# Splitting the shared-expert groups around the routed slots: two groups in front instead of three, with the Vector stream rearranged to match

A Trainium2 kernel in raw Bass, reviewed for correctness before it was run.

## The reference

~~~python
import numpy as np
import jax
import jax.numpy as jnp
def _softmax(x, axis=-1):
    return jax.nn.softmax(x, axis=axis)
def _gelu(x):
    return jax.nn.gelu(x, approximate=True)
def _silu(x):
    return jax.nn.silu(x)
def _sigmoid(x):
    return jax.nn.sigmoid(x)
def _layernorm(x, axis=-1, eps=1e-05):
    m = jnp.mean(x, axis=axis, keepdims=True)
    v = jnp.var(x, axis=axis, keepdims=True)
    return (x - m) / jnp.sqrt(v + eps)
def _scatter_add(tgt, idx, src, axis=0):
    return tgt.at[idx].add(src)
def _segment_sum(src, seg, n):
    return jax.ops.segment_sum(src, seg, n)
kernel_name = 'mk_xattn_ffn_d1_seqx_r4_2b2fab'
def setup_inputs(seed: int=0):
    np.random.seed(seed)
    _w = jnp.asarray
    def _rec_inputs():
        import jax
        import jax.numpy as jnp
        _rk = jax.random.key(seed)
        x = -0.0002928 + 1 * jax.random.normal(jax.random.fold_in(_rk, 1), (16, 128, 256), jnp.float32)
        _lenS = 128 - jax.random.randint(jax.random.fold_in(_rk, 7), (16,), 0, max(1, 128 // 4) + 1, jnp.int32)
        _lenS2 = 128 - jax.random.randint(jax.random.fold_in(_rk, 8), (16,), 0, max(1, 128 // 4) + 1, jnp.int32)
        _ctx_1024P = jax.random.normal(jax.random.fold_in(_rk, 11), (16, 16, 256), jnp.float32)
        _ctx_1024c = jax.random.dirichlet(jax.random.fold_in(_rk, 511), 0.3 * jnp.ones((16,), jnp.float32), (16, 128))
        _ctx_1024t = jnp.einsum('bsk,bkd->bsd', _ctx_1024c, _ctx_1024P)
        _ctx_1024t = _ctx_1024t * jax.lax.rsqrt(jnp.mean(jnp.square(_ctx_1024t)) + 1e-12) * 0.953939
        ctx_1024 = -1.39393e-06 + 0.999914 * (_ctx_1024t + 0.3 * jax.random.normal(jax.random.fold_in(_rk, 611), (16, 128, 256), jnp.float32))
        _validS = jnp.arange(128)[None, :] < _lenS[:, None]
        _validS2 = jnp.arange(128)[None, :] < _lenS2[:, None]
        _causal = jnp.tril(jnp.ones((128, 128), dtype=bool))
        mask_Bx1x1xS2_ik0 = jnp.where(jnp.broadcast_to(_validS2[:, None, None, :], (16, 1, 1, 128)), 0, 1).astype(jnp.int32)
        mask_1x1xSxS2_ik0 = jnp.where(jnp.broadcast_to(_validS2[0:1, None, None, :], (1, 1, 128, 128)), 0, 1).astype(jnp.int32)
        return (x, ctx_1024, mask_Bx1x1xS2_ik0, mask_1x1xSxS2_ik0)
    x, ctx_1024, mask_Bx1x1xS2_ik0, mask_1x1xSxS2_ik0 = _rec_inputs()
    def _L0_xattn_setup():
        import jax, jax.numpy as jnp
        import numpy as np
        E, H = (256, 16)
        N, S, T = (2, 512, 512)
        key = jax.random.key(seed)
        ks = jax.random.split(key, 8)
        scale = 1.0 / np.sqrt(E)
        q = jax.random.normal(ks[0], (N, S, E), dtype=jnp.float32)
        k = jax.random.normal(ks[1], (N, T, E), dtype=jnp.float32)
        v = jax.random.normal(ks[2], (N, T, E), dtype=jnp.float32)
        pad_mask = jax.random.randint(ks[3], (N, 1, 1, T), 0, 2, dtype=jnp.int32)
        subsq_mask = jnp.tril(jnp.ones((S, T), dtype=jnp.int32))[None, None]
        Wq = jax.random.normal(ks[4], (E, E), dtype=jnp.float32) * scale
        Wk = jax.random.normal(ks[5], (E, E), dtype=jnp.float32) * scale
        Wv = jax.random.normal(ks[6], (E, E), dtype=jnp.float32) * scale
        bq = jnp.zeros((E,), dtype=jnp.float32)
        bk = jnp.zeros((E,), dtype=jnp.float32)
        bv = jnp.zeros((E,), dtype=jnp.float32)
        return {'query': q, 'key': k, 'value': v, 'pad_mask': pad_mask, 'subsq_mask': subsq_mask, 'Wq': Wq, 'bq': bq, 'Wk': Wk, 'bk': bk, 'Wv': Wv, 'bv': bv}
    _L0_xattn_all = _L0_xattn_setup()
    _L0_xattn_in = {k: v for k, v in _L0_xattn_all.items() if k in ('Wq', 'bq', 'Wk', 'bk', 'Wv', 'bv')}
    del _L0_xattn_all
    def _L0_ffn_setup():
        import jax, jax.numpy as jnp
        import numpy as np
        D = 256
        E = 12
        HS = 2 * D
        HR = 3 * D
        TAU = 1.5
        def _geglu(h):
            a, g = jnp.split(h, 2, axis=-1)
            return a * jax.nn.gelu(g, approximate=False)
        key = jax.random.key(seed)
        ks = jax.random.split(key, 12)
        def xavier(k, shape):
            fan_in, fan_out = (shape[-2], shape[-1])
            lim = jnp.sqrt(6.0 / (fan_in + fan_out))
            return jax.random.uniform(k, shape, jnp.float32, -lim, lim)
        x = jax.random.normal(ks[0], (2, 256, D), jnp.float32)
        Ws1 = xavier(ks[1], (D, 2 * HS))
        bs1 = jnp.zeros((2 * HS,), jnp.float32)
        Ws2 = xavier(ks[2], (HS, D))
        bs2 = jnp.zeros((D,), jnp.float32)
        We1 = xavier(ks[3], (E, D, 2 * HR))
        be1 = jnp.zeros((E, 2 * HR), jnp.float32)
        We2 = xavier(ks[4], (E, HR, D))
        be2 = jnp.zeros((E, D), jnp.float32)
        Wr = xavier(ks[5], (D, E))
        br = jnp.zeros((E,), jnp.float32)
        return {'x': x, 'Ws1': Ws1, 'bs1': bs1, 'Ws2': Ws2, 'bs2': bs2, 'We1': We1, 'be1': be1, 'We2': We2, 'be2': be2, 'Wr': Wr, 'br': br}
    _L0_ffn_all = _L0_ffn_setup()
    _L0_ffn_in = {k: v for k, v in _L0_ffn_all.items() if k in ('Ws1', 'bs1', 'Ws2', 'bs2', 'We1', 'be1', 'We2', 'be2', 'Wr', 'br')}
    del _L0_ffn_all
    return {'x': x, 'ctx_1024': ctx_1024, 'mask_Bx1x1xS2_ik0': mask_Bx1x1xS2_ik0, 'mask_1x1xSxS2_ik0': mask_1x1xSxS2_ik0, 'L0_xattn_Wq': _L0_xattn_in['Wq'], 'L0_xattn_bq': _L0_xattn_in['bq'], 'L0_xattn_Wk': _L0_xattn_in['Wk'], 'L0_xattn_bk': _L0_xattn_in['bk'], 'L0_xattn_Wv': _L0_xattn_in['Wv'], 'L0_xattn_bv': _L0_xattn_in['bv'], 'L0_ffn_Ws1': _L0_ffn_in['Ws1'], 'L0_ffn_bs1': _L0_ffn_in['bs1'], 'L0_ffn_Ws2': _L0_ffn_in['Ws2'], 'L0_ffn_bs2': _L0_ffn_in['bs2'], 'L0_ffn_We1': _L0_ffn_in['We1'], 'L0_ffn_be1': _L0_ffn_in['be1'], 'L0_ffn_We2': _L0_ffn_in['We2'], 'L0_ffn_be2': _L0_ffn_in['be2'], 'L0_ffn_Wr': _L0_ffn_in['Wr'], 'L0_ffn_br': _L0_ffn_in['br']}
def reference(x, ctx_1024, mask_Bx1x1xS2_ik0, mask_1x1xSxS2_ik0, L0_xattn_Wq, L0_xattn_bq, L0_xattn_Wk, L0_xattn_bk, L0_xattn_Wv, L0_xattn_bv, L0_ffn_Ws1, L0_ffn_bs1, L0_ffn_Ws2, L0_ffn_bs2, L0_ffn_We1, L0_ffn_be1, L0_ffn_We2, L0_ffn_be2, L0_ffn_Wr, L0_ffn_br):
    import jax
    import jax.numpy as jnp
    def _L0_xattn_ref(query, key, value, pad_mask, subsq_mask, Wq, bq, Wk, bk, Wv, bv):
        import jax, jax.numpy as jnp
        import numpy as np
        E, H = (256, 16)
        N, S, T = (2, 512, 512)
        n, s, e = query.shape
        t = value.shape[1]
        d = e // H
        q = (query @ Wq.T + bq).reshape(n, s, H, d).transpose(0, 2, 1, 3)
        k = (key @ Wk.T + bk).reshape(n, t, H, d).transpose(0, 2, 1, 3)
        v = (value @ Wv.T + bv).reshape(n, t, H, d).transpose(0, 2, 1, 3)
        att = jnp.einsum('bhsd,bhtd->bhst', q, k) / jnp.sqrt(jnp.float32(d))
        att = jnp.where(pad_mask == 0, jnp.float32(-1000000000.0), att)
        att = jnp.where(subsq_mask == 0, jnp.float32(-1000000000.0), att)
        prob = jax.nn.softmax(att, axis=-1)
        out = jnp.einsum('bhst,bhtd->bhsd', prob, v)
        return out.transpose(0, 2, 1, 3).reshape(n, s, e)
    def _L0_ffn_ref(x, Ws1, bs1, Ws2, bs2, We1, be1, We2, be2, Wr, br):
        import jax, jax.numpy as jnp
        import numpy as np
        D = 256
        E = 12
        HS = 2 * D
        HR = 3 * D
        TAU = 1.5
        def _geglu(h):
            a, g = jnp.split(h, 2, axis=-1)
            return a * jax.nn.gelu(g, approximate=False)
        B, T, Dm = x.shape
        xf = x.reshape(-1, Dm)
        ys = _geglu(xf @ Ws1 + bs1) @ Ws2 + bs2
        logits = (xf @ Wr + br) / TAU
        top_val, top_idx = jax.lax.top_k(logits, 2)
        top_w = jax.nn.softmax(top_val, axis=-1)
        onehot = jax.nn.one_hot(top_idx, E, dtype=x.dtype)
        w = jnp.einsum('nke,nk->ne', onehot, top_w)
        h = jnp.einsum('nd,edh->enh', xf, We1) + be1[:, None, :]
        act = _geglu(h)
        yE = jnp.einsum('enh,ehd->end', act, We2) + be2[:, None, :]
        yr = jnp.einsum('end,ne->nd', yE, w)
        return (ys + yr).reshape(B, T, Dm)
    x = x + _L0_xattn_ref(_layernorm(x, axis=-1), ctx_1024, ctx_1024, mask_Bx1x1xS2_ik0, mask_1x1xSxS2_ik0, L0_xattn_Wq, L0_xattn_bq, L0_xattn_Wk, L0_xattn_bk, L0_xattn_Wv, L0_xattn_bv)
    x = x + _L0_ffn_ref(_layernorm(x, axis=-1), L0_ffn_Ws1, L0_ffn_bs1, L0_ffn_Ws2, L0_ffn_bs2, L0_ffn_We1, L0_ffn_be1, L0_ffn_We2, L0_ffn_be2, L0_ffn_Wr, L0_ffn_br)
    return x
_drawn_inputs = setup_inputs
def setup_inputs(seed=0):
    import zlib
    import numpy as np
    out = dict(_drawn_inputs(seed))
    spreads = {'L0_xattn_bq': (0.0, 0.1),
     'L0_xattn_bk': (0.0, 0.1),
     'L0_xattn_bv': (0.0, 0.1),
     'L0_ffn_bs1': (0.0, 0.1),
     'L0_ffn_bs2': (0.0, 0.1),
     'L0_ffn_be1': (0.0, 0.1),
     'L0_ffn_be2': (0.0, 0.1),
     'L0_ffn_br': (0.0, 0.1)}
    factors = {}
    for name, (base, spread) in spreads.items():
        noise = np.random.default_rng([zlib.crc32(name.encode()), seed]).standard_normal(out[name].shape)
        drawn = base * np.exp(spread * noise) if base else spread * noise
        out[name] = jnp.asarray(drawn.astype(out[name].dtype))
    for name, factor in factors.items():
        out[name] = (out[name] * factor).astype(out[name].dtype)
    return out
~~~

## The kernel before

This version passed the check below.

Parts that the change does not touch are left out, as marked.

~~~python
import math
import concourse.bass as bass
from concourse import mybir
P = 128
B, S, D = 16, 128, 256
H, HD = 16, 16
N = B * S
PAIRS = B // 2
E = 12
HR, HS = 3 * D, 2 * D
KC = D // P
TAU = 1.5
EPS = 1e-5
FILL = -1e30
TILES = N // P
SLOTS = (2 * N + (P - 1) * E + (E - 2)) // P
RING = 3
W1R, W2R = KC * 2 * HR, (HR // P) * D
W1S, W2S = KC * 2 * HS, (HS // P) * D
SLOT_W = 2 * (W1R + W2R)
VW = 2 * HD
BIAS_W = 2 * HR + D
ROWS = E + 4
SHARED_ROW, V_ROW, K_ROW, Q_ROW = E, E + 1, E + 2, E + 3
C_ID = 0
C_EVEN = P
C_ODD = C_EVEN + 1
C_LOB = C_ODD + 1
C_ROW = C_LOB + 1
C_RANK = C_ROW + 1
C_PART = C_RANK + E
C_STEP = C_PART + 1
C_REGION = C_STEP + E - 1
C_ALL = C_REGION + E
C_UP = C_ALL
REGION = N
REGIONS = E + 1
def build(nc, x_d, ctx_d, pad_d, sub_d, wq_d, wk_d, wv_d, bias_d, bst_d, tab_d, ws1_d, ws2_d, w1_d,
# ... lines 39 to 41 left out
    ALU, ACT, AX = mybir.AluOpType, mybir.ActivationFunctionType, mybir.AxisListType
    vec, act, pool, pe_ = nc.vector, nc.scalar, nc.gpsimd, nc.tensor
    rows_in = nc.dram_tensor("rows_in", (REGIONS * REGION, D), f32, kind="Internal").ap()
    rows_out = nc.dram_tensor("rows_out", (SLOTS * P, D), f32, kind="Internal").ap()
# ... lines 46 to 167 left out
    base_e = put("base_e", [P, E], f32, ub)
    euler = put("euler", [P, TILES], f32, ub)
    rden = put("rden", [P, H], f32, ub)
    ones_e = put("ones_e", [P, E], f32, [offset_of["rden"]])
    w_part = put("w_part", [P, TILES], f32, ub)
    minus = put("minus", [P, TILES], f32, ub)
    nmax = put("nmax", [P, 4, 2], f32, ub)
    assert ub[0] <= nc.sbuf_top, ub[0] - nc.sbuf_top
    rt = [offset_of["c_raw"] + size([P, KC, 256], f32)]
    pick1 = put("pick1", [P, TILES, E], f32, rt)
    pick2 = put("pick2", [P, TILES, E], f32, rt)
    chosen = put("chosen", [P, TILES, E], bf16, rt)
    before_b = put("before_b", [P, 2, E], bf16, rt)
    before_f = put("before_f", [P, E], f32, rt)
    assert rt[0] <= offset_of["xgh"]
    rt = [offset_of["up_bias"] + BIAS_W * 4]
    eq = put("eq", [P, TILES, E], f32, rt)
    cnt_i = put("cnt_i", [P, E], i32, rt)
    cnt_s = put("cnt_s", [P, E], i32, rt)
    tiles_e = put("tiles_e", [P, E], f32, rt)
    cum_e = put("cum_e", [P, E], f32, rt)
    assert rt[0] <= offset_of["mask_b"]
    rt = [offset_of["mask_b"]]
    past = put("past", [P, 3, E - 1], f32, rt)
    assert rt[0] <= offset_of["up_bias"] + 2 * BIAS_W * 4
    ga = [ring_at + SLOT_W * 4]
    gath = put("gath", [P, TILES, 2, D], f32, ga)
    ident = const[:, C_ID:C_ID + P]
    ps_s = nc.alloc_psum_tensor("ps_s", [P, 4, 512], f32)
    ps_t = nc.alloc_psum_tensor("ps_t", [P, 2, 512], f32)
    ps_o = nc.alloc_psum_tensor("ps_o", [P, 512], f32)
    ps_x = nc.alloc_psum_tensor("ps_x", [P, 512], f32)
    step_bank = [ps_x[:, :], ps_t[:, 1, :]]
    sum_bank = [ps_t[:, 0, 0:D], ps_o[:, 0:D]]
    hid_bank = [ps_t[:, 0, 0:D], ps_t[:, 1, 0:D], ps_s[:, 3, 0:D]]
    def sem(name):
        return nc.alloc_semaphore(name)
    ident_in, const_in, x_in, x_next_in, x_third_in, x_rest_in, ctx_in, ctx_next_in, wq_in, wk_in, wv_in = map(sem, (
        "ident_in", "const_in", "x_in", "x_next_in", "x_third_in", "x_rest_in", "ctx_in", "ctx_next_in",
        "wq_in", "wk_in", "wv_in"))
    bias_in, mask_in, pad_rest_in, zero_out, shared_in = map(sem, (
        "bias_in", "mask_in", "pad_rest_in", "zero_out", "shared_in"))
    masks_ready, wk_hi, wq_hi, wv_hi, wk_lo, wq_lo, wv_lo = map(sem, (
        "masks_ready", "wk_hi", "wq_hi", "wv_hi", "wk_lo", "wq_lo", "wv_lo"))
    bias_cut_done, bias_ready, cut_ready, c_hi, c_split = map(sem, (
        "bias_cut_done", "bias_ready", "cut_ready", "c_hi", "c_split"))
    scores_ready, shifted, maxed, exp_done, pt_ready, pt_copied, pv_done, normed = map(sem, (
        "scores_ready", "shifted", "maxed", "exp_done", "pt_ready", "pt_copied", "pv_done", "normed"))
    ot_copied, ot_ready = sem("ot_copied"), sem("ot_ready")
    added, idents_ready, setup_ready = sem("added"), sem("idents_ready"), sem("setup_ready")
    router_in, upper_in = sem("router_in"), sem("upper_in")
    v_ones = sem("v_ones")
    xb_ready, xb_hi, xb_free, ln1_var, ln1_rs, ln2_var, ln2_rs, xn1_ready, xn2_ready, xn2_saved = map(sem, (
        "xb_ready", "xb_hi", "xb_free", "ln1_var", "ln1_rs", "ln2_var", "ln2_rs", "xn1_ready",
        "xn2_ready", "xn2_saved"))
    vstep, nstep, ln1_bn, pstep, pstep2, pconv = map(sem, (
        "vstep", "nstep", "ln1_bn", "pstep", "pstep2", "pconv"))
    zero_ready = sem("zero_ready")
    chosen_ready, ranks_ready, tables_ready, rows_ready, scattered, ex_ready, gap_ready = map(sem, (
        "chosen_ready", "ranks_ready", "tables_ready", "rows_ready", "scattered", "ex_ready", "gap_ready"))
    out_rows_ready = sem("out_rows_ready")
    slots_ready, rows_spread = sem("slots_ready"), sem("rows_spread")
    weights_ready, wstep = sem("weights_ready"), sem("wstep")
    xt_ready, xt_hi, xt_lo = map(sem, ("xt_ready", "xt_hi", "xt_lo"))
    xrow_in = [sem("xrow_in0"), sem("xrow_in1")]
    y_out = [sem("y_out0"), sem("y_out1")]
    up_ready = [sem(f"up_ready{i}") for i in range(3)]
    up_copied = [sem(f"up_copied{i}") for i in range(3)]
    first_bias_in, up_bias_in = sem("first_bias_in"), sem("up_bias_in")
    gelu_done = [sem(f"gelu_done{i}") for i in range(3)]
    hid_done = [sem(f"hid_done{i}") for i in range(3)]
    ht_ready = [sem(f"ht_ready{i}") for i in range(3)]
    ht_hi = [sem(f"ht_hi{i}") for i in range(3)]
    ht_lo = [sem(f"ht_lo{i}") for i in range(3)]
    y_ready, y_done, shared_bias_in = map(sem, (
        "y_ready", "y_done", "shared_bias_in"))
    y_half = sem("y_half")
    xg_ready, xg_hi, xg_lo, chunk_up, gated, hidden, hidden_hi, hidden_lo, down_done, sums_ready, sums_done = map(sem, (
        "xg_ready", "xg_hi", "xg_lo", "chunk_up", "gated", "hidden", "hidden_hi", "hidden_lo",
        "down_done", "sums_ready", "sums_done"))
    raw1_in, raw2_in, conv_hi, converted = map(sem, ("raw1_in", "raw2_in", "conv_hi", "converted"))
    gathered = [sem(f"gathered{t}") for t in range(TILES)]
    combined, stored = sem("combined"), sem("stored")
    HI = ["k", "q", "xT"]
    FIRST = ["xT", "k", "q", "v"]
    HI_FIRST = [s for s in FIRST if s in HI]
    first_bank = [ps_s[:, 0, :], ps_x[:, :], ps_s[:, 1, :], ps_t[:, 1, :]]
    def keys_of(km, a):
        return km[:, a, :, :, :].rearrange("p r b t -> p (r b t)")
    MASK_A, MASK_B = 2, 8
    BATCHES = ((0, 8), (8, 12), (12, 16))
    BATCH_OF = {PAIRS - 2: 0, PAIRS - 1: 1}
    def batch_in(p):
        return BATCH_OF.get(p) if isinstance(p, int) else None
    def order(p, first, last):
        if last:
            return ["r", "l", "n"]
        if first:
            return ["xT", "k", "q", "v", "xT"]
        if isinstance(p, int) and p == 1:
            return ["k", "q", "v", "xT"]
        if isinstance(p, int) and p == PAIRS - 2:
            return ["r", "k", "q", "v", "l", "n", "R", "L"]
        return ["r", "k", "q", "v", "l", "xT"]
    def base_of(p, first):
        if first:
            return len(FIRST)
        if isinstance(p, int) and p in (1, PAIRS - 1):
            return len(FIRST) + 5 if p == 1 else base_of(PAIRS - 2, False) + 8
        return 6 * p + len(FIRST) - 3
    def index_of(s, p, first, last, again=False):
        todo = order(p, first, last)
        return base_of(p, first) + (todo.index(s, todo.index(s) + 1) if again else todo.index(s))
    def bank_of(s, p, first, last, again=False):
        return index_of(s, p if isinstance(p, int) else 0, first, last, again) % 2
    def hi_index(s, p, first, again=False):
        if first:
            return len(HI_FIRST) + (["xT", "k", "q", "xT"].index(s, 1 if again else 0))
        return len(HI_FIRST) + 4 + (p - 1) * 3 + HI.index(s)
    def each_pair(eng, body):
        body(0, 0, True, False)
        body(1, 1, False, False)
        with eng.Fori(0, (PAIRS - 4) // 2) as i:
            body(i * 2 + 2, 0, False, False)
            body(i * 2 + 3, 1, False, False)
        body(PAIRS - 2, 0, False, False)
        body(PAIRS - 1, 1, False, True)
    UNITS = 4 * PAIRS
    PIECES = HR // D
    CHUNKS = HS // P
    FRONT_G = 3
    GROUPS = TILES // 2
    FRONT = 2 * FRONT_G
    BACK_PLACE = E % RING
    BACK_CHUNKS = CHUNKS * (GROUPS - FRONT_G)
    def chunk(g, c):
        return CHUNKS * g + c
    def chunk_buf(g, c):
        return chunk(g - FRONT_G if g >= FRONT_G else g, c) % 3
    FILLS, FILL_ROWS = REGIONS, REGION // P
    FILLS_FIRST = FILLS - 2 * (PAIRS - 4)
    OUT_ROWS = E // (PAIRS - 4)
    LAST_R = base_of(PAIRS - 1, False)
    PAIR_STEPS_END = base_of(PAIRS - 1, False) + len(order(PAIRS - 1, False, True))
    block = nc.Block()
    with block:
        @block.sync
        def _(sp):
            def load_ctx(pp):
                sp.dma_start(c_raw[:, :, :], ctx_d[:, bass.ds(pp * 256, 256)].rearrange("(c p) n -> p c n", p=P))\
                    .then_inc(ctx_in, 16)
            load_ctx(0)
            sp.dma_start(x_all[:, 0:2 * D].rearrange("p (t d) -> p t d", d=D),
                         x_d[0:2 * P, :].rearrange("(t p) d -> p t d", p=P)).then_inc(x_in, 16)
            sp.dma_start(wq_raw[:, :, :], wq_d.rearrange("(c p) n -> p c n", p=P)).then_inc(wq_in, 16)
            sp.dma_start(const[:, P:], const_d[:, P:C_ALL]).then_inc(const_in, 16)
            sp.dma_start(sub_b[:, :], sub_d).then_inc(mask_in, 16)
            sp.dma_start(pad_b[:, 0:MASK_A * S], pad_d[0:MASK_A * S].partition_broadcast(P)).then_inc(mask_in, 16)
            sp.dma_start(wv_raw[:, :, :], wv_d.rearrange("(c p) n -> p c n", p=P)).then_inc(wv_in, 16)
            sp.dma_start(bias_raw[:, :], tab_d).then_inc(bias_in, 16)
            sp.dma_start(x_all[:, 2 * D:4 * D].rearrange("p (t d) -> p t d", d=D),
                         x_d[2 * P:4 * P, :].rearrange("(t p) d -> p t d", p=P)).then_inc(x_next_in, 16)
            sp.dma_start(ctx_next[:, :, :], ctx_d[:, 256:512].rearrange("(c p) n -> p c n", p=P)).then_inc(ctx_next_in, 16)
            sp.dma_start(x_all[:, 4 * D:6 * D].rearrange("p (t d) -> p t d", d=D),
                         x_d[4 * P:6 * P, :].rearrange("(t p) d -> p t d", p=P)).then_inc(x_third_in, 16)
            sp.dma_start(pad_b[:, MASK_A * S:], pad_d[MASK_A * S:].partition_broadcast(P)).then_inc(pad_rest_in, 16)
            sp.dma_start(x_all[:, 6 * D:].rearrange("p (t d) -> p t d", d=D),
                         x_d[6 * P:, :].rearrange("(t p) d -> p t d", p=P)).then_inc(x_rest_in, 16)
            sp.dma_start(upper[:, :], const_d[:, C_UP:]).then_inc(upper_in, 16)
            sp.dma_start(wr[:, :, :], wr_d.rearrange("(c p) n -> p c n", p=P)).then_inc(router_in, 16)
            sp.dma_start(br[:, :], br_d.partition_broadcast(P)).then_inc(router_in, 16)
            sp.wait_ge(c_split, 1)
            load_ctx(2)
            sp.wait_ge(wk_lo, 1)
            sp.wait_ge(wq_lo, 1)
            sp.wait_ge(wv_lo, 1)
            sp.dma_start(stage1[:, 0:W1S].rearrange("p (c n) -> p c n", c=KC),
                         ws1_d.rearrange("(c p) n -> p c n", p=P)).then_inc(shared_in, 16)
            sp.dma_start(stage2[:, 0:W2S].rearrange("p (c n) -> p c n", n=D),
                         ws2_d.rearrange("(c p) n -> p c n", p=P)).then_inc(shared_in, 16)
            sp.dma_start(bst[:, :], bst_d).then_inc(shared_bias_in, 16)
            def fill(c):
                sp.dma_start(rows_in[bass.ds(c * FILL_ROWS * P, FILL_ROWS * P), :]
                             .rearrange("(p r) d -> p (r d)", p=P).rearrange("p (r n) -> p r n", n=2 * D),
                             y_row[:, :, :].rearrange("p (o t) d -> p o (t d)", o=1).broadcast_to([P, FILL_ROWS // 2, 2 * D]))\
                    .then_inc(zero_out, 16)
            def fill_out(c):
                sp.dma_start(rows_out[bass.ds(c * OUT_ROWS * P + (SLOTS - E) * P, OUT_ROWS * P), :]
                             .rearrange("(p r) d -> p (r d)", p=P).rearrange("p (r n) -> p r n", n=D),
                             y_row[:, 0:1, :].broadcast_to([P, OUT_ROWS, D])).then_inc(zero_out, 16)
            sp.wait_ge(zero_ready, 1)
            fill(0)
            def save_xn2(q):
                sp.wait_ge(xn2_ready, q + 1)
                sp.dma_start(xn2_all[:, bass.ds(q * 2 * D, 2 * D)], xn2p[:, :, :].rearrange("p t d -> p (t d)")).then_inc(xn2_saved, 16)
            def pair(p, first):
                if first:
                    sp.wait_ge(c_split, 3)
                    load_ctx(3)
                    for c in range(1, FILLS_FIRST):
                        fill(c)
                else:
                    save_xn2(p - 1)
                    sp.wait_ge(c_split, p + 3)
                    load_ctx(p + 3)
                    for k in range(2):
                        fill(p * 2 + (FILLS_FIRST - 2 + k))
                    fill_out(p - 1)
            pair(0, True)
            with sp.Fori(1, PAIRS - 3) as p:
                pair(p, False)
            save_xn2(PAIRS - 4)
            for q in range(PAIRS - 3, PAIRS):
                save_xn2(q)
            def row_of(s):
                return sp.value_load(tab_row[0:1, bass.ds(s, 1)], min_val=0, max_val=(REGIONS * REGION // P - 1) * P)
            def load_slot(s, par):
                row = row_of(s)
                if not (isinstance(s, int) and s < 2):
                    sp.wait_ge(xt_ready, s - 1)
                sp.dma_start(xrow[:, par, :], rows_in[bass.ds(row, P), :]).then_inc(xrow_in[par], 16)
            def store_y(s, par):
                sp.wait_ge(y_done, s + 1)
                sp.dma_start(rows_out[bass.ds(s * P, P), :], y_row[:, par, :]).then_inc(y_out[par], 16)
            sp.wait_ge(xn2_saved, 16 * PAIRS)
            sp.wait_ge(scattered, 16 * 2 * TILES)
            sp.dma_start(xrow[:, 0, :], rows_in[0:P, :]).then_inc(xrow_in[0], 16)
            sp.wait_ge(tables_ready, 1)
            for s in range(1, 3):
                load_slot(s, s % 2)
            assert (SLOTS - 3) % 2 == 0
            with sp.Fori(0, (SLOTS - 3) // 2) as i:
                for k in range(2):
                    load_slot(i * 2 + (3 + k), (3 + k) % 2)
                    store_y(i * 2 + k, k)
            for i in range(3):
                store_y(SLOTS - 3 + i, (SLOTS - 3 + i) % 2)
            for t in range(TILES):
                sp.wait_ge(combined, 2 * (t + 1))
                sp.dma_start(out_d[t * P:(t + 1) * P, :], x_all[:, t * D:(t + 1) * D]).then_inc(stored, 16)
            sp.wait_ge(stored, 16 * TILES)
        @block.tensor
        def _(pe):
            def transposes(dst, src, n):
                for c in range(KC):
                    for b in range(n):
                        last = pe_.transpose(dst[:, (c * n + b) * P:(c * n + b + 1) * P],
                                             src[:, b, c * P:(c + 1) * P], ident)
                return last
            def step(s, pp, par, idx, bank, first=False, parts=(0, 1)):
                if not first and 0 in parts:
                    pe.wait_ge(xb_free, idx - 1)
                ps = first_bank[idx] if first else step_bank[bank]
                if s == "xT":
                    pe.wait_ge(xn1_ready, pp + 1)
                    last = transposes(ps, xn1, 2)
                elif s in "qk":
                    wh, wl = (wqh, wql) if s == "q" else (wkh, wkl)
                    hi, lo = (xTh1, xTl1) if s == "q" else (cTh[par], cTl[par])
                    if s == "k" and 0 in parts:
                        pe.wait_ge(c_split, pp + 1)
# ... lines 429 to 515 left out
            SPIN = 1
# ... lines 517 to 733 left out
            SH, RANKS_IN = RING - 1, 1
            TURN = 10
# ... lines 736 to 824 left out
        def _(sc):
# ... lines 826 to 1020 left out
            ATURN = 6
# ... lines 1022 to 1046 left out
        def _(ve):
# ... lines 1048 to 1236 left out
            def rank_step(idx, bank, batch):
                ve.wait_ge(xb_ready, idx + 1)
                ve.wait_ge(xb_free, idx)
                positions(step_bank[bank], batch).then_inc(xb_free, 1)
            def x_group_lo(g):
                ve.wait_ge(xg_hi, g + 1)
                vec.tensor_tensor(xgl[:, :, :], ps_x[:, :].rearrange("p (c n) -> p c n", c=KC),
                                  xgh[:, :, :].bitcast(f32), ALU.subtract).then_inc(xg_lo, 1)
            def last_pair(p):
# ... lines 1246 to 1248 left out
                residual(p - 1, 1)
                x_group_lo(0)
                softmax_shift(p * 4 + 2, 2, p * 2 + 1)
                softmax_shift(p * 4 + 3, 3, p * 2 + 1)
# ... lines 1253 to 1314 left out
            LAST = len(BATCHES) - 1
# ... lines 1316 to 1339 left out
                chain(vec.tensor_scalar(tiles_e[:, :], cnt_s[:, :], 1.0, None, ALU.max))
                chain(vec.tensor_tensor_scan(cum_e[:, :], ones_e[:, :], tiles_e[:, :], 0.0, ALU.mult, ALU.add))
            def slot_columns():
                chain(vec.tensor_copy(tab_cum[:, :], cum_e[:, :]))
                chain(vec.tensor_scalar(tab_out[:, 0:1], tab_cum[:, E - 2:E - 1], 1.0, None, ALU.add))
                chain(vec.tensor_scalar(tab_half[:, 0:1], tab_out[:, 0:1], 1, None, ALU.logical_shift_right))
                vec.tensor_scalar(tab_half[:, 1:2], tab_cum[:, E - 2:E - 1], 1, None, ALU.logical_shift_right)
                part = const[:, C_PART:C_PART + 1]
                chain(vec.tensor_scalar(past[:, 0, :], cum_e[:, 0:E - 1], part, None, ALU.is_le))
                vec.tensor_tensor(past[:, 1, :], past[:, 0, :], const[:, C_STEP:C_STEP + E - 1], ALU.mult)
                chain(vec.tensor_tensor(past[:, 2, :], past[:, 0, :], tiles_e[:, 0:E - 1], ALU.mult))
                chain(vec.tensor_reduce(slot_col[:, :], past[:, :, :], AX.X, ALU.add))
                chain(vec.scalar_tensor_tensor(slot_f[:, :], slot_col[:, 2:3], -1.0, part, ALU.mult, ALU.add))
                vec.scalar_tensor_tensor(slot_col[:, 2:3], slot_col[:, 0:1], float(REGION // P), slot_f[:, :],
                                         ALU.mult, ALU.add).then_inc(slots_ready, 1)
                chain(vec.tensor_tensor(base_e[:, :], cum_e[:, :], tiles_e[:, :], ALU.subtract))
                chain(vec.scalar_tensor_tensor(base_e[:, :], base_e[:, :], float(P), const[:, C_REGION:C_REGION + E],
                                               ALU.mult, ALU.subtract))
            def slot_tables():
                ve.wait_ge(rows_spread, 1)
                expert, place, row = (ps_t[:, 1, j * SLOTS:(j + 1) * SLOTS] for j in range(3))
                vec.tensor_scalar(tab_out[:, :], tab_half[:, :], 16.0, None, ALU.mult)
                vec.tensor_scalar(tab_row[:, :], row, float(P), None, ALU.mult)
                vec.tensor_copy(tab_ring[:, :], place)
                vec.tensor_scalar(tab_need[:, :], expert, 2.0, None, ALU.add).then_inc(tables_ready, 1)
            def chunk_gate(g, c):
                b = chunk_buf(g, c)
                ve.wait_ge(gated, chunk(g, c) + 1)
                if g == FRONT_G and c < PIECES:
                    ve.wait_ge(ht_ready[b], SLOTS)
                elif chunk(g, c) >= 3:
                    ve.wait_ge(hidden_lo, chunk(g, c) - 2)
                vec.scalar_tensor_tensor(ag[b][:, 0, :], ps_s[:, c, 0:D], bst[:, c:c + 1], ag[b][:, 1, :],
                                         ALU.add, ALU.mult).then_inc(hidden, 1)
            def hidden_low(g, c):
                b = chunk_buf(g, c)
                ve.wait_ge(hidden_hi, chunk(g, c) + 1)
                vec.tensor_tensor(hTl[b][:, :, :], ag[b][:, 0, :].rearrange("p (t n) -> p t n", t=2),
                                  hTh[b][:, :, :].bitcast(f32), ALU.subtract).then_inc(hidden_lo, 1)
            def sums(g):
                ve.wait_ge(sums_ready, g + 1)
                for t in range(2):
                    a = x_all[:, (2 * g + t) * D:(2 * g + t + 1) * D]
                    last = vec.tensor_tensor(a, sum_bank[t], a, ALU.add)
                last.then_inc(sums_done, 1)
            def add_bias(s, i, place):
                cols = slice(i * 2 * D, (i + 1) * 2 * D)
                bias = up_bias[:, bass.ds(place, 1), cols].rearrange("p o n -> p (o n)")
                ve.wait_ge(up_ready[i], s + 1)
                if not (isinstance(s, int) and s == 0):
                    ve.wait_ge(ht_ready[i], s)
                vec.tensor_tensor(ag[i][:, :, :].rearrange("p a n -> p (a n)"), ps_s[:, i, :], bias, ALU.add)\
                    .then_inc(up_copied[i], 1)
            def gate(s, i):
                ve.wait_ge(gelu_done[i], s + 1)
                vec.tensor_tensor(ag[i][:, 0, :], ag[i][:, 0, :], ps_s[:, i, D:2 * D], ALU.mult).then_inc(hid_done[i], 1)
            def hid_lo(s, i):
                ve.wait_ge(ht_hi[i], s + 1)
                vec.tensor_tensor(hTl[i][:, :, :], hid_bank[i].rearrange("p (c n) -> p c n", c=2),
                                  hTh[i][:, :, :].bitcast(f32), ALU.subtract).then_inc(ht_lo[i], 1)
            def x_lo(s):
                ve.wait_ge(xt_hi, s + 1)
                vec.tensor_tensor(xTl[:, :, :], ps_x[:, 0:D].rearrange("p (c n) -> p c n", c=KC),
                                  xTh[:, :, :].bitcast(f32), ALU.subtract).then_inc(xt_lo, 1)
            def y_low(s, place):
                bias = up_bias[:, bass.ds(place, 1), 2 * HR:BIAS_W].rearrange("p o n -> p (o n)")
                ve.wait_ge(y_ready, s + 1)
                vec.tensor_tensor(y_lo[:, :], ps_o[:, D:2 * D], bias, ALU.add).then_inc(y_half, 1)
            def y_copy(s, par, turn):
                if not (isinstance(turn, int) and turn == 0):
                    ve.wait_ge(y_out[par], 16 * turn)
                ve.wait_ge(y_half, s + 1)
                vec.tensor_tensor(y_row[:, par, :], ps_o[:, 0:D], y_lo[:, :], ALU.add).then_inc(y_done, 1)
            def ring_place(s):
                return ve.value_load(tab_ring[0:1, bass.ds(s, 1)], min_val=0, max_val=RING - 1)
            def tile(s, par, turn, prev, place, last=False):
                hid_lo(s - 1, 0)
                add_bias(s, 0, place)
                hid_lo(s - 1, 1)
                gate(s, 0)
                add_bias(s, 1, place)
                hid_lo(s - 1, 2)
                gate(s, 1)
                add_bias(s, 2, place)
                if last:
                    x_group_lo(FRONT_G)
                else:
                    x_lo(s + 1)
                gate(s, 2)
                following = None if last else ring_place(s + 1)
                y_low(s - 1, prev)
                y_copy(s - 1, par, turn)
                return following
            ln2_apply(PAIRS - 2)
            norm(PAIRS - 1, 0)
            residual(PAIRS - 1, 0)
            choose(0, 1)
            choose(1, 1)
            ve.wait_ge(shared_bias_in, 16)
            norm(PAIRS - 1, 1)
            residual(PAIRS - 1, 1)
            router("l", PAIRS - 2, LAST_R + 1, 1)
            chunk_gate(0, 0)
            chunk_gate(0, 1)
            rank_step(LAST_R + 2, 1, 1)
            hidden_low(0, 0)
            hidden_low(0, 1)
            chunk_gate(0, 2)
            chunk_gate(0, 3)
            ln2_apply(PAIRS - 1)
            ve.wait_ge(xb_free, LAST_R + 3)
            row_numbers(1)
            x_group_lo(1)
            hidden_low(0, 2)
            router("l", PAIRS - 1, PAIR_STEPS_END + 1, 1)
            ve.wait_ge(xb_free, PAIR_STEPS_END + 2)
            choose(0, LAST)
            hidden_low(0, 3)
            choose(1, LAST)
            chunk_gate(1, 0)
            chunk_gate(1, 1)
            last_positions()
            row_numbers(LAST)
            hidden_low(1, 0)
            sums(0)
            hidden_low(1, 1)
            chunk_gate(1, 2)
            hidden_low(1, 2)
            tile_counts()
            slot_columns()
            x_group_lo(2)
            chunk_gate(1, 3)
            hidden_low(1, 3)
            chunk_gate(2, 0)
            sums(1)
            hidden_low(2, 0)
            slot_tables()
            chunk_gate(2, 1)
            hidden_low(2, 1)
            chunk_gate(2, 2)
            hidden_low(2, 2)
            chunk_gate(2, 3)
            hidden_low(2, 3)
            x_lo(0)
            out_places()
            out_rows()
            ve.wait_ge(first_bias_in, 16)
            add_bias(0, 0, 0)
            sums(FRONT_G - 1)
            gate(0, 0)
            add_bias(0, 1, 0)
            gate(0, 1)
            add_bias(0, 2, 0)
            x_lo(1)
            gate(0, 2)
            ve.wait_ge(tables_ready, 1)
            def tiles(first, last, prev, place):
                for s in range(first, last):
                    following = tile(s, (s - 1) % 2, (s - 1) // 2, prev, place, s == SLOTS - 1)
                    prev, place = place, following
                return prev, place
            VTURN = 12
            ahead = (SLOTS - 3) % VTURN + 1
            assert ahead % 2
            prev, place = tiles(1, 3, ring_place(0), ring_place(1))
            tiles(3, ahead, prev, place)
            with ve.Fori(0, (SLOTS - 3) // VTURN) as i:
                prev, place = ring_place(i * VTURN + (ahead - 1)), ring_place(i * VTURN + ahead)
                for k in range(VTURN):
                    following = tile(i * VTURN + (ahead + k), k % 2, i * (VTURN // 2) + (ahead - 1 + k) // 2, prev, place)
                    prev, place = place, following
            tiles(SLOTS - 2, SLOTS, ring_place(SLOTS - 3), ring_place(SLOTS - 2))
            def combine(t):
                ve.wait_ge(gathered[t], 32)
                if t == 0:
                    ve.wait_ge(weights_ready, 1)
                ve.wait_ge(sums_done, t // 2 + 1)
                a = x_all[:, t * D:(t + 1) * D]
                for k in range(2):
                    vec.scalar_tensor_tensor(a, gath[:, t, k, :], w_top[:, k, t:t + 1], a, ALU.mult, ALU.add)\
                        .then_inc(combined, 1)
                    ve.wait_ge(combined, 2 * t + k + 1)
            def after_chunk(t):
                return (5 * t) // 4 + 4
            BETWEEN = [t for t in range(TILES - 2) if after_chunk(t) < CHUNKS * (GROUPS - FRONT_G)]
            def combine_behind(g, c):
                for t in BETWEEN:
                    if after_chunk(t) == CHUNKS * (g - FRONT_G) + c:
                        combine(t)
            hid_lo(SLOTS - 1, 0)
            hid_lo(SLOTS - 1, 1)
            hid_lo(SLOTS - 1, 2)
            chunk_gate(FRONT_G, 0)
            chunk_gate(FRONT_G, 1)
            y_low(SLOTS - 1, ring_place(SLOTS - 1))
            y_copy(SLOTS - 1, (SLOTS - 1) % 2, (SLOTS - 1) // 2)
            chunk_gate(FRONT_G, 2)
            for g in range(FRONT_G, GROUPS):
                if g == FRONT_G:
                    for c in range(PIECES):
                        hidden_low(g, c)
                else:
                    chunk_gate(g, 0)
                    hidden_low(g, 0)
                    chunk_gate(g, 1)
                    sums(g - 1)
                    hidden_low(g, 1)
                    combine_behind(g, 0)
                    chunk_gate(g, 2)
                    hidden_low(g, 2)
                    combine_behind(g, 1)
                if g + 1 < GROUPS:
                    x_group_lo(g + 1)
                if g > FRONT_G:
                    combine_behind(g, 2)
                chunk_gate(g, 3)
                hidden_low(g, 3)
                combine_behind(g, 3)
            sums(GROUPS - 1)
            for t in range(len(BETWEEN), TILES):
                combine(t)
        @block.gpsimd
        def _(gp):
            def rstd(var_sem, out_sem, mv, ve_t, rs_t, q, step_sem):
                gp.wait_ge(var_sem, q + 1)
                pool.tensor_tensor(ve_t[:, :], mv[:, :, 1], eps[:, :], ALU.add).then_inc(step_sem, 1)
                gp.wait_ge(step_sem, q + 1)
                pool.tensor_tensor(rs_t[:, :], ve_t[:, :], half[:, :], ALU.pow).then_inc(out_sem, 1)
            def convert(src, hi_ap, lo_ap, count, between=None):
                n = src.shape[1]
                for c in range(0, n, PIECE):
                    last = pool.tensor_scalar(hi_ap[:, c:c + PIECE], src[:, c:c + PIECE], 1.0, 0.0, ALU.mult, ALU.add)
                last.then_inc(conv_hi, 1)
                gp.wait_ge(conv_hi, count)
                for c in range(0, n, PIECE):
                    if between and c == PIECE:
                        between()
                    last = pool.tensor_tensor(lo_ap[:, c:c + PIECE], src[:, c:c + PIECE],
                                              hi_ap[:, c:c + PIECE].bitcast(f32), ALU.subtract)
                return last
            def convert_down(src, both_ap, count):
                both = both_ap.rearrange("p (c h n) -> p c h n", h=2, n=D)
                raw = src.rearrange("p (c n) -> p c n", n=D)
                for c in range(0, raw.shape[1], 2):
                    last = pool.tensor_scalar(both[:, c:c + 2, 0, :], raw[:, c:c + 2, :], 1.0, 0.0, ALU.mult, ALU.add)
                last.then_inc(conv_hi, 1)
                gp.wait_ge(conv_hi, count)
                for c in range(0, raw.shape[1], 2):
                    last = pool.tensor_tensor(both[:, c:c + 2, 1, :], raw[:, c:c + 2, :],
                                              both[:, c:c + 2, 0, :].bitcast(f32), ALU.subtract)
                return last
            SH, PIECE = RING - 1, 512
            def split_ctx(q):
                raw = ctx_next if q == 1 else c_raw
                if q == 1:
                    gp.wait_ge(ctx_next_in, 16)
                else:
                    gp.wait_ge(ctx_in, 16 * max(q, 1))
                if q >= 2:
                    gp.wait_ge(xb_free, index_of("v", q - 3, q == 3, False) + 1 if q > 2 else FIRST.index("v") + 1)
                hi, lo = cTh[q % 2], cTl[q % 2]
                pool.tensor_scalar(hi[:, :, :], raw[:, :, :], 1.0, 0.0, ALU.mult, ALU.add).then_inc(c_hi, 1)
                gp.wait_ge(c_hi, q + 1)
                pool.tensor_tensor(lo[:, :, :], raw[:, :, :], hi[:, :, :].bitcast(f32), ALU.subtract).then_inc(c_split, 1)
            def normalise_x(q):
                rstd(ln1_var, ln1_rs, mv1, ve1, rs1, q, pstep)
                gp.wait_ge(ln1_rs, q + 1)
                if q:
                    gp.wait_ge(xb_ready, first_step("xT", q - 1) + 1)
                for b in range(2):
                    last = pool.tensor_scalar(xn1[:, b, :], x_all[:, (2 * q + b) * D:(2 * q + b + 1) * D], mv1[:, b, 0:1],
                                              rs1[:, b:b + 1], ALU.subtract, ALU.mult)
                last.then_inc(xn1_ready, 1)
# ... lines 1613 to 1797 left out
def kernel(**inputs):
# ... lines 1799 to 1841 left out
    args = [nc.dram_tensor(f"in_{n}", a.shape, mybir.dt.from_np(a.dtype), kind="ExternalInput").ap()
            for n, a in arrays.items()]
    out = nc.dram_tensor("out_0", (N, D), mybir.dt.float32, kind="ExternalOutput").ap()
# ... lines 1845 to 1848 left out
~~~

## The change

The shared expert's eight token groups are divided into some computed before the routed expert slots and the rest computed after them. This version lowers `FRONT_G` from 3 to 2, so the slot tables and the first routed slot are reached sooner and six groups run behind the slots. The Vector stream loses its hand-placed steps for group 2. `sums(FRONT_G - 1)` now covers group 1, and the tail loop takes group 2 along with the others, with the combines still threaded between its chunks.

~~~diff
--- before.py
+++ after.py
@@ -294,9 +294,9 @@
         body(PAIRS - 1, 1, False, True)
     UNITS = 4 * PAIRS
     PIECES = HR // D
     CHUNKS = HS // P
-    FRONT_G = 3
+    FRONT_G = 2
     GROUPS = TILES // 2
     FRONT = 2 * FRONT_G
     BACK_PLACE = E % RING
     BACK_CHUNKS = CHUNKS * (GROUPS - FRONT_G)
@@ -1466,21 +1466,11 @@
             chunk_gate(1, 2)
             hidden_low(1, 2)
             tile_counts()
             slot_columns()
-            x_group_lo(2)
             chunk_gate(1, 3)
             hidden_low(1, 3)
-            chunk_gate(2, 0)
-            sums(1)
-            hidden_low(2, 0)
             slot_tables()
-            chunk_gate(2, 1)
-            hidden_low(2, 1)
-            chunk_gate(2, 2)
-            hidden_low(2, 2)
-            chunk_gate(2, 3)
-            hidden_low(2, 3)
             x_lo(0)
             out_places()
             out_rows()
             ve.wait_ge(first_bias_in, 16)
~~~

## The check

The check is the build for the chip, then a run in the instruction-level simulator with its race detector on. The run must end, and the outputs must be finite and agree with the reference within bounds. The ways it can end:

A. it passes
B. a data race: two accesses to the same memory (SBUF, PSUM or DRAM) that nothing orders, a PSUM bank conflict among them
C. a semaphore race: a wait that different increments can meet, or an increment or clear that is not ordered with a wait and can change what the wait sees
D. deadlock or hang: instructions wait on each other for ever, whether the build finds the cycle, the simulator stops, or the run times out
E. NaN or inf turns up in an output or on the way
F. wrong values: finite, but they differ from the reference by more than the check allows
G. a read of memory that was never written or still holds another tile's data, or an access out of bounds
H. the build refuses the kernel: no space, an operand or instruction that the hardware rules do not allow, or a check of the builder such as low-precision accumulation
I. the chip stops the program with an error

## The review, before the run

Constants after the change: `GROUPS` is 8, `CHUNKS` is 4 and `PIECES` is 3. There are 8 front chunks and 24 back chunks, where there were 12 and 20.

**Front, Vector stream.**
- `x_group_lo` runs for groups 0 and 1. Group 2 comes from `x_group_lo(FRONT_G)` in the last tile, which waits `xg_hi` for 3. No group is skipped or repeated.
- `sums(0)` stays in place. The explicit `sums(1)` is gone, and `sums(FRONT_G - 1)` after `add_bias(0, 0, 0)` replaces it. Each group is still summed once.
- `slot_tables()` still follows `slot_columns()`, so `slots_ready` precedes the wait on `rows_spread`. Where the tensor engine issues that spread is not shown. A place tied to group 2 would also stall.

**Buffers `ag`, `hTh`, `hTl`.**
- Eight front chunks is not a multiple of 3, so front chunks 5, 6 and 7 lie in buffers 2, 0 and 1.
- `chunk_buf` restarts at 0 for the back groups. Chunks (2,0..2) wait `ht_ready[b]` for `SLOTS`.
- Chunk (2,3) has number 11 and uses buffer 0. It waits `hidden_lo` for 9, which covers chunk 8, the previous user of buffer 0. Safe.
- `add_bias(0, i, 0)` rewrites `ag` after every front `hidden_low` on the same engine, and each of those waited `hidden_hi`. That covers the reads that `hidden_hi` signals, as far as shown.

**PSUM.** `sum_bank[0]` and `hid_bank[0]` share `ps_t[:, 0, 0:D]`. The relative order of the last front `sums` and slot 0 is as before. The guard on the tensor engine is not visible.

**Tail: `combine` against `sums`.** This place deserves the least trust. `combine(t)` executes `ve.wait_ge(sums_done, t // 2 + 1)`. In the code shown, the only increment of `sums_done` is `last.then_inc(sums_done, 1)` inside `sums`, on the same Vector stream. Each combine must therefore stand after the needed `sums` in program order.

Placement comes from `after_chunk(t) = (5 * t) // 4 + 4`, matched with `CHUNKS * (g - FRONT_G) + c`. The formula counts from the first back chunk and was not adjusted. In iteration g, `sums(g - 1)` has run before any `combine_behind(g, ...)`, so `sums_done` is g there.

With `FRONT_G = 2`:
- t=6: place 11, g=3, c=3. Needs 4, but `sums(2)` at g=3 brings the count only to 3.<probe>no</probe>
<title>Splitting the shared-expert groups around the routed slots: two groups in front instead of three, with the Vector stream rearranged to match</title>
<intent>The shared expert's eight token groups are divided into some computed before the routed expert slots and the rest computed after them. This version lowers `FRONT_G` from 3 to 2, so the slot tables and the first routed slot are reached sooner and six groups run behind the slots. The Vector stream loses its hand-placed steps for group 2. `sums(FRONT_G - 1)` now covers group 1, and the tail loop takes group 2 along with the others, with the combines still threaded between its chunks.</intent>
<review>Constants after the change: `GROUPS` is 8, `CHUNKS` is 4 and `PIECES` is 3. There are 8 front chunks and 24 back chunks, where there were 12 and 20.

**Tail: `combine` against `sums`.** This place deserves the least trust. `combine(t)` executes `ve.wait_ge(sums_done, t // 2 + 1)`. In the code shown, the only increment of `sums_done` is `last.then_inc(sums_done, 1)` inside `sums`, on the same Vector stream. Each combine must therefore stand after the `sums` it needs in program order.

Placement comes from `after_chunk(t)`, which returns `(5 * t) // 4 + 4`, matched with `CHUNKS * (g - FRONT_G) + c`. It counts from the first back chunk and was not adjusted. In iteration g, `sums(g - 1)` runs before any `combine_behind(g, ...)`, so `sums_done` can reach g there and no more.

With `FRONT_G = 2`:
- t=6: place 11, g=4, c=3. It needs 4 and 4 is available.
- t=8: place 14, g=5, c=2. It needs 5 and 5 is available.
- t=10: place 16, g=6, c=0. It needs 6 and 6 is available.
- t=11: place 17, g=6, c=1. It needs 6 and 6 is available.
- t=12: place 19, g=6, c=3. It needs 7 and only 6 is available.
- t=13: place 20, g=7, c=0. It needs 7 and 7 is available, but this point is never reached.

`combine(12)` therefore waits for `sums(6)`, which the same engine issues only in iteration g=7. The Vector stream blocks on its own later instruction. No other engine can help: the tensor engine can raise `sums_ready`, but only Vector turns that into `sums_done`. The sync engine then waits for `combined` at 26 and never stores tile 12.

With `FRONT_G = 3`, place 19 fell in g=7, after `sums(6)`, so the count was exactly 7. The old schedule had no slack at t=12, and moving the origin by one group breaks it. `BETWEEN` also grows from 13 tiles to 14, because `after_chunk(13)` is 20, below 24. That one is harmless by itself.

**Front, Vector stream.**
- `x_group_lo` runs for groups 0 and 1. Group 2 comes from `x_group_lo(FRONT_G)` in the last tile, which waits `xg_hi` for 3. No group is skipped or repeated.
- `sums(0)` stays, and `sums(FRONT_G - 1)` takes over the removed `sums(1)`. Each group is summed once.
- `slot_tables()` still follows `slot_columns()`, so `slots_ready` precedes the wait on `rows_spread`. Where the tensor engine issues that spread is not shown. A place tied to group 2 would also stall.

**Buffers `ag`, `hTh`, `hTl`.**
- Front chunks 5, 6 and 7 lie in buffers 2, 0 and 1, and `chunk_buf` restarts at 0 for the back groups.
- Chunks (2,0) to (2,2) wait `ht_ready[b]` for `SLOTS`.
- Chunk (2,3) is number 11 in buffer 0 and waits `hidden_lo` for 9, which covers chunk 8, the previous user. Safe.
- `add_bias(0, i, 0)` rewrites `ag` after every front `hidden_low` on the same engine, and each of those waited `hidden_hi`. That covers the reads that `hidden_hi` signals, as far as shown.

**PSUM.** `sum_bank[0]` and `hid_bank[0]` share `ps_t[:, 0, 0:D]`. The order of the last front `sums` against slot 0 is as before. The tensor engine's guard is not visible.

**Shapes, space and numerics.** No allocation or operand shape in the shown code depends on `FRONT_G`, and the arithmetic is the same per group.

An earlier race in the hidden streams, from buffer numbering that assumed 12 front chunks, is possible but less likely.

Chances: A 3%, B 4%, C 2%, D 87%, E 1%, F 1%, G 1%, H 1%, I 0%.
Forecast: D.

## The result

The version deadlocked.

~~~text
DeadlockException: Deadlock detected!
simulate(): machine quiescent with 7 timeline(s) still parked — deadlock:
  core 0 I-415: parked on SemWait { wait: SyncWait { sync_type: semaphore, id: 238, ant_name: Some("combined"), wait_mode: sem_ge_imm, wait_value: Some(26), wait_reg: None }, receive_overhead_ns: 0 }
  core 0 I-4944: parked on SemWait { wait: SyncWait { sync_type: semaphore, id: 214, ant_name: Some("hidden_lo"), wait_mode: sem_ge_imm, wait_value: Some(29), wait_reg: None }, receive_overhead_ns: 12 }
  core 0 I-5877: parked on SemWait { wait: SyncWait { sync_type: semaphore, id: 212, ant_name: Some("hidden"), wait_mode: sem_ge_imm, wait_value: Some(29), wait_reg: None }, receive_overhead_ns: 4 }
  core 0 I-8282: parked on SemWait { wait: SyncWait { sync_type: semaphore, id: 217, ant_name: Some("sums_done"), wait_mode: sem_ge_imm, wait_value: Some(7), wait_reg: None }, receive_overhead_ns: 7 }
  core 0 I-8284: parked on DeviceAcquire { device: Engine { engine: DVE, component: WAIT_STAGE }, role: OTHER, parts: DeviceParts { mask: 65535, mode: 0 } }
  core 0 I-8287: parked on DeviceAcquire { device: Engine { engine: DVE, component: WAIT_STAGE }, role: OTHER, parts: DeviceParts { mask: 65535, mode: 0 } }
  core 0 I-9238: parked on SemWait { wait: SyncWait { sync_type: semaphore, id: 96, ant_name: Some("barrier_Pool_Activation_PE_DVE_SP_gather"), wait_mode: sem_ge_imm, wait_value: Some(4), wait_reg: None }, receive_overhead_ns: 8 }
  Core 0: DVE waits for an instruction of its own.
  The program has branches, so an instruction said to be still to come may never run.
  Core 0: DVE is stuck at I-8282 (TensorScalarPtr, kernel.py:1509): sums_done (Sem217) is 6 and must be >= 7. DVE I-8296 (TensorTensor, kernel.py:1383) would add 1, but comes 8 instructions after this wait, on the same engine; 1 more instruction would add to it.
  Core 0: SP is stuck at I-415 (DMACopy, kernel.py:407): combined (Sem238) is 24 and must be >= 26. DVE I-8282 (TensorScalarPtr, kernel.py:1509) would add 1, but DVE is stuck at it; 7 more instructions would add to it.
  Core 0: PE is stuck at I-4944 (EventSemaphore, just before kernel.py:660): hidden_lo (Sem214) is 28 and must be >= 29. DVE I-8290 (TensorTensor, kernel.py:1377) would add 1, but comes 4 instructions after I-8282, where DVE is stuck; 3 more instructions would add to it.
[cut]
~~~

## The repair

A later version passed the same check. Against the failing version:

~~~diff
--- before.py
+++ after.py
@@ -1504,19 +1504,19 @@
                 if t == 0:
                     ve.wait_ge(weights_ready, 1)
                 ve.wait_ge(sums_done, t // 2 + 1)
                 a = x_all[:, t * D:(t + 1) * D]
                 for k in range(2):
                     vec.scalar_tensor_tensor(a, gath[:, t, k, :], w_top[:, k, t:t + 1], a, ALU.mult, ALU.add)\
                         .then_inc(combined, 1)
                     ve.wait_ge(combined, 2 * t + k + 1)
             def after_chunk(t):
-                return (5 * t) // 4 + 4
+                return (3 * t) // 2 + 4
             BETWEEN = [t for t in range(TILES - 2) if after_chunk(t) < CHUNKS * (GROUPS - FRONT_G)]
             def combine_behind(g, c):
                 for t in BETWEEN:
                     if after_chunk(t) == CHUNKS * (g - FRONT_G) + c:
                         combine(t)
             hid_lo(SLOTS - 1, 0)
             hid_lo(SLOTS - 1, 1)
             hid_lo(SLOTS - 1, 2)
             chunk_gate(FRONT_G, 0)
~~~

## Why

**The fault.** `combine(t)` executes `ve.wait_ge(sums_done, t // 2 + 1)`. The printed code raises `sums_done` only in `sums`, with `last.then_inc(sums_done, 1)`, and that runs on the same Vector stream. A combine can therefore finish only if the `sums` it needs comes earlier in that stream.

Two things fix the place of each combine that stands between the tail's chunks. `after_chunk(t)` gave `(5 * t) // 4 + 4`, a chunk number counted from the first back chunk. `combine_behind(g, c)` turns that number into a group by comparing it with `CHUNKS * (g - FRONT_G) + c`. The change lowered `FRONT_G` from 3 to 2 and left `after_chunk` alone, so every place now falls one group earlier in g. The need of each tile, `t // 2 + 1`, did not move.

**The count.** In a tail iteration with g above `FRONT_G`, `sums(g - 1)` stands before all four `combine_behind(g, ...)` calls. `sums_done` is then g and no more. Tile 12 needs 12 // 2 + 1 = 7, and its place is 60 // 4 + 4 = 19.

- With `FRONT_G = 3`, 19 = 4 * 4 + 3 gives g=7, c=3. The count there is 7, exactly enough.
- With `FRONT_G = 2`, 19 = 4 * 4 + 3 gives g=6, c=3. The count there is 6.

Tile 12 is the only one that fails. For t from 0 to 11 the place gives a group number at least equal to the need. Tile 13, at place 20, falls in g=7 and needs 7.

**The order of events.** The waiter is `combine(12)`, issued by `combine_behind(6, 3)` at the end of iteration g=6. The holder is `sums(6)`, issued as `sums(g - 1)` in iteration g=7, later on the same engine. Vector blocks at the wait and never reaches it. The tool says the same: `sums_done` "is 6 and must be >= 7", and the instruction that would add 1 "comes 8 instructions after this wait, on the same engine".

The other parked waits follow from this.
- `combined` is 24, two for each of tiles 0 to 11, and SP wants 26 for tile 12.
- `hidden_lo` is 28, because `hidden_low(6, 3)` ran just before, and PE wants 29, which is `hidden_low(7, 0)`.
- A wait for `hidden` at 29 needs `chunk_gate(7, 0)`, also behind the block.

**The repair.** Its one changed line is `return (3 * t) // 2 + 4`. Tile 12 moves to place 22, and 22 = 4 * 5 + 2 gives g=7, c=2, after `sums(6)`, where the count is 7. Tile 13 moves to place 23, g=7, c=3, and also needs 7. Tile 10 stays in g=6 with exactly the 6 it needs. All places are below 24, so `BETWEEN` still holds 14 tiles, and tiles 14 and 15 follow `sums(GROUPS - 1)`.

This is a cure. The wait keeps its value, and only the place where the combine is issued changes. The removed group 2 steps of the front stream play no part, since the repaired version passes without them.

The evidence does not show why the slope was raised. A larger offset, such as 5, would put tile 12 at place 20, also in g=7 (not run).

## On a chip

The kernel would hang on a chip as well (not run), because the increment stands behind its own wait in one engine's program. This rests on the code and on the Trainium skill, whose ScalarE/VectorE queues are strict FIFO (PSUM — Partial Sum Buffer) and which lists an unsatisfiable set of semaphore waits among the causes of a hang (Debugging Trainium Hangs).

## The review in hindsight

The review named the fault and the letter. The deciding step was to see that `sums_done` is raised only on the stream that waits for it, which turns the question whether the wait can be met into one of program order. It then worked `after_chunk` through with numbers: "t=12: place 19, g=6, c=3. It needs 7 and only 6 is available." It also forecast the sync engine's wait for `combined` at 26, which the tool reports.

There is a real flaw in the text as printed. It opens with a broken-off draft holding a false line: "t=6: place 11, g=3, c=3. Needs 4, but `sums(2)` at g=3 brings the count only to 3." Place 11 is 4 * 2 + 3, so with `FRONT_G = 2` it belongs to g=4, where the count is 4 and tile 6 passes. The later list corrects this without saying so. A reader who stopped at the draft would have the right letter for the wrong tile. The line `if after_chunk(t) == CHUNKS * (g - FRONT_G) + c:` settles the group by one division.

The list also leaves out tiles 0 to 5, 7 and 9. They pass, but the text does not show it.

## What to carry to other kernels

When a split point or loop origin moves, recompute every schedule formula that counts from it, for every item, against the waits whose values count from the absolute start. Where a semaphore is raised only by the engine that waits on it, the wait can be met only by an increment that is earlier in program order, so check that the increment stands earlier in that stream; this does not make the wait itself superfluous. Look first at the items that had exactly the needed count before the change: here tile 12 had 7 of 7, and a shift by one group left it with 6.
